# A change to a kernel

A Trainium2 kernel in Tile for eight cores. Each change is traced through the code before it is run; then its result is given, and at the end why.

## The inputs

From the reference program:

~~~python
kernel_name = 'mk_adj_ffn_d1_adj_256_592363'
~~~

The reference program's inputs, by name, type and shape, before any split over the cores:

~~~text
x: bfloat16 [2708, 256]
adj: bfloat16 [2708, 2708]
L0_gnn_gat_W: bfloat16 [3, 256, 256]
L0_gnn_gat_a: bfloat16 [3, 512, 1]
L0_gnn_edge_Wih: bfloat16 [768, 256]
L0_gnn_edge_Whh: bfloat16 [768, 256]
L0_gnn_edge_bih: bfloat16 [768]
L0_gnn_edge_bhh: bfloat16 [768]
L0_gnn_node_Wih: bfloat16 [768, 256]
L0_gnn_node_Whh: bfloat16 [768, 256]
L0_gnn_node_bih: bfloat16 [768]
L0_gnn_node_bhh: bfloat16 [768]
L0_ffn_Wr: bfloat16 [256, 8]
L0_ffn_br: bfloat16 [8]
L0_ffn_W1: bfloat16 [8, 256, 512]
L0_ffn_b1: bfloat16 [8, 512]
L0_ffn_W2: bfloat16 [8, 512, 256]
L0_ffn_b2: bfloat16 [8, 256]
L0_ffn_gamma: bfloat16 [256]
L0_ffn_beta: bfloat16 [256]
~~~

## The kernel

This version passes the check below. Lines that stand in the diff are not repeated here, as marked.

~~~python
import ml_dtypes
import numpy as np
import concourse.bass as bass
from concourse import mybir
from concourse.alu_op_type import AluOpType as OP
from concourse.masks import make_identity
from concourse.mybir import ActivationFunctionType as AF
N, H, NH, F, E = 2708, 256, 3, 512, 8
R = 340
NB = 22
RT = [(0, 128), (128, 128), (256, 84)]
BIG = 1e30
GROUP = [list(range(8))]
f32, bf = mybir.dt.float32, mybir.dt.bfloat16
UNITS = [(t, i, 128, [(i, 128 * t, 0, 128)]) for t in range(2) for i in range(NH)]
UNITS += [(2, 3, 126, [(0, 256, 0, 84), (1, 256, 84, 42)]), (3, 4, 126, [(1, 298, 0, 42), (2, 256, 42, 84)])]
def cb(b):
    return 128 * b if b < 21 else N - 128
def input_shard_spec():
    return {}
def _consts():
# ... lines 22 to 36 stand in the diff
    x, adj, out = ins["x"], ins["adj"], outs[0]
    AXX = mybir.AxisListType.X
    pid = nc.partition_id()
    last = pid // 7
    def within(e, lo, hi):
        return nc.s_assert_within(e, lo, hi, skip_runtime_bounds_check_because="pid is below 8")
    start = [within(pid * R + 128 * t - last * 12, 0, N - RT[t][1]) for t in range(3)]
# ... lines 44 to 50 stand in the diff
        tc.sbuf_pool(name="tmp", bufs=2) as tmp,
        tc.psum_pool(name="ps", bufs=4) as ps,
        tc.psum_pool(name="pg", bufs=2) as pg,
        tc.psum_pool(name="pa", bufs=1) as pa,
    ):
# ... lines 56 to 85 stand in the diff
        def rsqrt(dst, src, p, k):
            G.tensor_scalar(out=dst, in0=src, scalar1=1e-5, scalar2=None, op0=OP.add)
            G.tensor_tensor(out=dst, in0=dst, in1=nhalf[0:p, 0:k], op=OP.pow)
        def layer_stats(src, mvs, rs, k):
# ... lines 90 to 225 stand in the diff
        Y.dma_start(out=Wrb[:], in_=ins["L0_ffn_Wr"][:, :].rearrange("(h p) e -> p h e", p=128))
        brb = w.tile([128, E], bf, name="brb")
        Y.dma_start(out=brb[:], in_=ins["L0_ffn_br"][:].partition_broadcast(128))
        gbb = w.tile([128, 2, H], bf, name="gbb")
        Y.dma_start(out=gbb[:, 0], in_=ins["L0_ffn_gamma"][:].partition_broadcast(128))
        Y.dma_start(out=gbb[:, 1], in_=ins["L0_ffn_beta"][:].partition_broadcast(128))
        rm_d = np.zeros((8, 128, 3), ml_dtypes.bfloat16)
        for r in range(8):
            for t, (o, n) in enumerate(RT):
                for p in range(n):
                    rm_d[r, p, t] = 0.0 if (r == 7 and o + p < 12) else 1.0
        rmt = nc.inline_tensor(rm_d, name="rowmask")
        rmf = w.tile([128, 3], bf, name="rmf")
# ... lines 239 to 245 stand in the diff
        x2 = w.tile([128, 3, H], f32, name="x2")
        G.memset(x2[:, 2], 0.0)
        def neighbour_sum():
            for b_ in range(2):
                nsp = pa.tile([128, 512], f32, name=f"nsp{b_}", tag=["rz", "nn"][b_])
                for b in range(NB):
                    T.matmul(nsp[:, 0:R], lhsT=hb[:, b, 128 * b_ : 128 * b_ + 128], rhs=A_T[:, b], start=(b == 0), stop=(b == NB - 1))
                S.copy(nsT[:, b_], nsp[:, 0:R])
        def gru_prep():
            layer_stats(X6[:, 3:6], mv[:, 3:6], rstd[:, 3:6], 3)
            for t in range(3, 6):
                V.tensor_scalar(out=hh[:, t], in0=X6[:, t], scalar1=mv[:, t, 0:1], scalar2=rstd[:, t : t + 1], op0=OP.subtract, op1=OP.mult)
            tp = bank("tph", bf)
            for b_ in range(2):
                for t in range(3):
                    T.transpose(tp[:, 128 * (3 * b_ + t) : 128 * (3 * b_ + t) + 128], hh[:, 3 + t, 128 * b_ : 128 * b_ + 128], ident[:])
            S.copy(hT[:].rearrange("p a t c -> p (a t c)"), tp[:, 0:768])
            for k in range(4):
                for b_ in range(2):
                    tp = bank("tpg", bf)
                    for q in range(6):
                        T.transpose(tp[:, 128 * q : 128 * q + 128], gru[:, k, q, 128 * b_ : 128 * b_ + 128], ident[:])
                    S.copy(gT[:, k, b_], tp[:, 0:768])
        def gru_cell(k, t, inT, base, dst):
            o, n = RT[t]
            rz = pa.tile([128, 512], f32, name="rz", tag="rz")
            nn = pa.tile([128, 512], f32, name="nn", tag="nn")
            T.matmul(rz[0:n], lhsT=ones[0:2, 0:n], rhs=brow[:, k, 0], start=True, stop=False)
            T.matmul(nn[0:n], lhsT=ones[0:2, 0:n], rhs=brow[:, k, 1], start=True, stop=False)
            for b_ in range(2):
                T.matmul(rz[0:n], lhsT=hT[:, b_, t, 0:n], rhs=gT[:, 2 * k + 1, b_, 0:512], start=False, stop=False)
                T.matmul(nn[0:n, 256:512], lhsT=hT[:, b_, t, 0:n], rhs=gT[:, 2 * k + 1, b_, 512:768], start=False, stop=False)
            for b_ in range(2):
                T.matmul(rz[0:n], lhsT=inT(b_), rhs=gT[:, 2 * k, b_, 0:512], start=False, stop=(b_ == 1))
                T.matmul(nn[0:n, 0:256], lhsT=inT(b_), rhs=gT[:, 2 * k, b_, 512:768], start=False, stop=(b_ == 1))
            th = tmp.tile([128, 512], bf, name="th")
            S.activation(out=th[0:n], in_=rz[0:n], func=AF.Tanh, scale=0.5)
            u = tmp.tile([128, H], f32, name="u")
            V.scalar_tensor_tensor(out=u[0:n], in0=th[0:n, 0:256], scalar=1.0, in1=nn[0:n, 256:512], op0=OP.add, op1=OP.mult)
            V.scalar_tensor_tensor(out=u[0:n], in0=u[0:n], scalar=0.5, in1=nn[0:n, 0:256], op0=OP.mult, op1=OP.add)
            nt = tmp.tile([128, H], bf, name="nt")
            S.activation(out=nt[0:n], in_=u[0:n], func=AF.Tanh)
            zg = tmp.tile([128, H], bf, name="zg")
            V.tensor_scalar(out=zg[0:n], in0=th[0:n, 256:512], scalar1=0.5, scalar2=0.5, op0=OP.mult, op1=OP.add)
            dd = tmp.tile([128, H], bf, name="dd")
            V.tensor_tensor(out=dd[0:n], in0=hh[0:n, 3 + t], in1=nt[0:n], op=OP.subtract)
            V.tensor_tensor(out=dd[0:n], in0=dd[0:n], in1=zg[0:n], op=OP.mult)
            V.tensor_tensor(out=dd[0:n], in0=dd[0:n], in1=nt[0:n], op=OP.add)
            V.scalar_tensor_tensor(out=dst[0:n, t], in0=dd[0:n], scalar=dcol[0:n, t : t + 1], in1=base, op0=OP.mult, op1=OP.add)
        def edge_gru(t):
            o, n = RT[t]
            gru_cell(0, t, lambda b_: nsT[:, b_, o : o + n], X6[0:n, 3 + t], xe)
        mv2 = w.tile([128, 3, 2], f32, name="mv2")
        rs2 = w.tile([128, 3], f32, name="rs2")
        tf = xe
        tb = w.tile([128, 3, H], bf, name="tb")
        tT = w.tile([128, 2, 3, 128], bf, name="tT")
        rmb = w.tile([128, 3, 128], bf, name="rmb")
        G.tensor_copy(rmb[:], rmf[:].unsqueeze(2).broadcast_to([128, 3, 128]))
        def second_norm(t):
            layer_stats(x2[:, t : t + 1], mv2[:, t : t + 1], rs2[:, t : t + 1], 1)
            V.tensor_scalar(out=tb[:, t], in0=x2[:, t], scalar1=mv2[:, t, 0:1], scalar2=rs2[:, t : t + 1], op0=OP.subtract, op1=OP.mult)
            V.tensor_scalar(out=tf[:, t], in0=x2[:, t], scalar1=mv2[:, t, 0:1], scalar2=rs2[:, t : t + 1], op0=OP.subtract, op1=OP.mult)
            tp = bank("tpt", bf)
            for b_ in range(2):
                T.transpose(tp[:, 128 * b_ : 128 * b_ + 128], tb[:, t, 128 * b_ : 128 * b_ + 128], ident[:])
            S.copy(tT[:, :, t], tp[:, 0:256].rearrange("p (a c) -> p a c", a=2))
        GT = w.tile([128, NH, 2, R], bf, name="GT")
        esT = w.tile([128, 2, R], bf, name="esT")
# ... lines 315 to 353 stand in the diff
            gn = tmp.tile([128, H], bf, name="gn")
            S.activation(out=gn[0:n], in_=gp[0:n], func=AF.Copy, scale=iden[0:n, u : u + 1])
            gt = bank("gt", bf)
            for b_ in range(2):
                T.transpose(gt[:, 128 * b_ : 128 * b_ + n], gn[0:n, 128 * b_ : 128 * b_ + 128], ident[0:n, 0:n])
            gt3 = gt[:, 0:256].rearrange("p (a c) -> p a c", a=2)
            for i, r0, p0, m in parts:
                S.copy(GT[:, i, :, r0 : r0 + m], gt3[:, :, p0 : p0 + m])
        def node(t):
            o, n = RT[t]
            ep = bank("ep")
            ep3 = ep[:, 0:256].rearrange("p (a c) -> p a c", a=2)
            for a_ in range(2):
                for i in range(NH):
                    for b_ in range(2):
                        T.matmul(ep3[:, a_, 0:n], lhsT=gw[:, i, b_, 128 * a_ : 128 * a_ + 128], rhs=GT[:, i, b_, o : o + n], start=(i + b_ == 0), stop=(i + b_ == 3))
            S.mul(esT[:, :, o : o + n], ep3[:, :, 0:n], 1.0 / NH)
# ... lines 371 to 400 stand in the diff
        for e in range(E):
            Y.dma_start(out=W1[:, e], in_=ins["L0_ffn_W1"][e].rearrange("(h p) f -> p h f", p=128))
        for e in range(E):
            Y.dma_start(out=W2[:, e], in_=ins["L0_ffn_W2"][e].rearrange("(q p) d -> p q d", p=128))
        tpb = bank("tpb", bf)
        T.transpose(tpb[:, 0:32], b1q[:], ident[0:32, 0:32])
        b1T = w.tile([128, E, 4], f32, name="b1T")
# ... lines 408 to 414 stand in the diff
        for b_ in range(2):
            for t in range(3):
                T.matmul(csp[:, 128 * b_ : 128 * b_ + 128], lhsT=tb[:, t, 128 * b_ : 128 * b_ + 128], rhs=rmb[:, t], start=(t == 0), stop=(t == 2))
        csb = ov.tile([128, 2, 128], f32, name="csb", offset=46336)
        V.tensor_copy(csb[:].rearrange("p a c -> p (a c)"), csp[:, 0:256])
        lgp = bank("lgp")
        for b_ in range(2):
            T.matmul(lgp[:, 0:E], lhsT=csb[:, b_], rhs=Wr[:, b_], start=(b_ == 0), stop=(b_ == 1))
        lgs = w.tile([128, E], f32, name="lgs")
        V.tensor_copy(lgs[:], lgp[:, 0:E])
        lga = w.tile([128, 8, E], f32, name="lga")
        gather(lga[:], lgs[:], "R p f -> S p R f")
        tTf = tT[:].rearrange("p a t c -> p a (t c)")
        rt = w.tile([128, 16, 8], f32, name="rt")
        V.tensor_reduce(out=rt[:, 0], in_=lga[:].rearrange("p s e -> p e s"), axis=AXX, op=OP.add)
        V.scalar_tensor_tensor(out=rt[:, 1], in0=rt[:, 0], scalar=1.0 / N, in1=brb[:], op0=OP.mult, op1=OP.add)
        def softmax8(dst, src, c):
            V.tensor_reduce(out=rt[:, 10, c : c + 1], in_=src, axis=AXX, op=OP.max, negate=True)
            S.activation(out=dst, in_=src, func=AF.Exp, bias=rt[:, 10, c : c + 1], accum_out=rt[:, 11, c : c + 1])
            V.reciprocal(rt[:, 12, c : c + 1], rt[:, 11, c : c + 1])
            V.tensor_scalar(out=dst, in0=dst, scalar1=rt[:, 12, c : c + 1], scalar2=None, op0=OP.mult)
        softmax8(rt[:, 2], rt[:, 1], 0)
        cap = float(np.ceil(N * 1.25 / E))
        V.tensor_scalar(out=rt[:, 3], in0=rt[:, 2], scalar1=float(N), scalar2=cap, op0=OP.mult, op1=OP.max)
        V.reciprocal(rt[:, 4], rt[:, 3])
        V.scalar_tensor_tensor(out=rt[:, 5], in0=rt[:, 4], scalar=cap, in1=rt[:, 2], op0=OP.mult, op1=OP.mult)
        softmax8(rt[:, 6], rt[:, 5], 1)
        S.activation(out=warm[:], in_=rt[:, 6, 0:1], func=AF.Gelu)
        V.max(rt[:, 7], rt[:, 6])
        ix = w.tile([128, 8], mybir.dt.uint32, name="ix")
        V.max_index(ix[:], rt[:, 7], rt[:, 6])
        wt = w.tile([128, 4], f32, name="wt")
        V.tensor_tensor(out=wt[:, 0:1], in0=rt[:, 7, 0:1], in1=rt[:, 7, 1:2], op=OP.subtract)
        S.activation(out=wt[:, 1:2], in_=wt[:, 0:1], func=AF.Tanh, scale=0.5)
        V.tensor_scalar(out=wt[:, 2:3], in0=wt[:, 1:2], scalar1=0.5, scalar2=0.5, op0=OP.mult, op1=OP.add)
        V.tensor_scalar(out=wt[:, 3:4], in0=wt[:, 1:2], scalar1=-0.5, scalar2=0.5, op0=OP.mult, op1=OP.add)
        W1s = late[:, 0:2048].rearrange("p (k h f) -> p k h f", k=2, h=2)
        W2s = late[:, 2048:4096].rearrange("p (k q d) -> p k q d", k=2, q=4)
        b1s = w.tile([128, 2, 4], f32, name="b1s")
        b2s = w.tile([1, 2, H], bf, name="b2s")
        for k in range(2):
            ev = V.value_load(ix[0:1, k : k + 1], min_val=0, max_val=E - 1)
            V.tensor_copy(W1s[:, k].unsqueeze(1), W1[:, bass.ds(ev, 1)])
            V.tensor_copy(b1s[:, k].unsqueeze(1), b1T[:, bass.ds(ev, 1)])
            V.tensor_scalar(out=W2s[:, k].unsqueeze(1), in0=W2[:, bass.ds(ev, 1)], scalar1=wt[:, 2 + k : 3 + k], scalar2=None, op0=OP.mult)
            V.tensor_scalar(out=b2s[:, k].unsqueeze(1), in0=b2r[:, bass.ds(ev, 1)], scalar1=wt[0:1, 2 + k : 3 + k], scalar2=None, op0=OP.mult)
        yps = [pa.tile([128, 512], f32, name="yp0", tag="rz"), pa.tile([128, 512], f32, name="yp1", tag="nn")]
        yp = [yps[0][:, 0:256], yps[1][:, 0:256], pg.tile([128, H], f32, name="yp2", tag="g")[:]]
        hid = ov.tile([128, 2, 4, 384], bf, name="hid", offset=47360)
        for t, (o, n) in enumerate(RT):
            for k in range(2):
                T.matmul(yp[t][0:n], lhsT=ones[0:1, 0:n], rhs=b2s[:, k], start=(k == 0), stop=False)
        for k in range(2):
            for q in range(4):
                hp = bank("hp")
                for b_ in range(2):
                    T.matmul(hp[:, 0:R], lhsT=W1s[:, k, b_, 128 * q : 128 * q + 128], rhs=tTf[:, b_, 0:R], start=(b_ == 0), stop=(b_ == 1))
                S.activation(out=hid[:, k, q, 0:R], in_=hp[:, 0:R], func=AF.Gelu, bias=b1s[:, k, q : q + 1])
                for t, (o, n) in enumerate(RT):
                    T.matmul(yp[t][0:n], lhsT=hid[:, k, q, o : o + n], rhs=W2s[:, k, q], start=False, stop=(k == 1 and q == 3))
        fin = ov.tile([128, 3, H], bf, name="fin", offset=53504)
        G.memset(fin[:, 2], 0.0)
        yt = ov.tile([128, 3, H], f32, name="yt", offset=55040)
        mv3 = w.tile([128, 3, 2], f32, name="mv3")
        rs3 = w.tile([128, 3], f32, name="rs3")
        for t, (o, n) in enumerate(RT):
            G.tensor_tensor(out=x2[0:n, t], in0=x2[0:n, t], in1=gbb[0:n, 1], op=OP.add)
        oall = w.tile([128, 8, 3, H], bf, name="oall", tag="hall")
        for t, (o, n) in enumerate(RT):
            V.tensor_tensor(out=yt[0:n, t], in0=yp[t][0:n], in1=tf[0:n, t], op=OP.add)
            st6 = tmp.tile([128, 6], f32, name="stn")
            V.bn_stats(out=st6[0:n], in_=yt[0:n, t])
            V.bn_aggr(out=mv3[0:n, t], in_=st6[0:n])
            rsqrt(rs3[0:n, t : t + 1], mv3[0:n, t, 1:2], n, 1)
            V.tensor_scalar(out=yt[0:n, t], in0=yt[0:n, t], scalar1=mv3[0:n, t, 0:1], scalar2=rs3[0:n, t : t + 1], op0=OP.subtract, op1=OP.mult)
            V.tensor_tensor(out=yt[0:n, t], in0=yt[0:n, t], in1=gbb[0:n, 0], op=OP.mult)
            V.tensor_tensor(out=fin[0:n, t], in0=yt[0:n, t], in1=x2[0:n, t], op=OP.add)
        gather(oall[:].rearrange("p s t k -> p s (t k)"), fin[:].rearrange("p t k -> p (t k)"), "R p f -> S p R f")
        body = out[0 : 7 * R, :].rearrange("(s r) d -> r s d", r=R)
        for t, (o, n) in enumerate(RT):
            Y.dma_start(out=body[o : o + n], in_=oall[0:n, 0:7, t])
            skip = 12 if t == 0 else 0
            base = N - R + o
            S.dma_start(out=out[base + skip : base + n, :], in_=oall[skip:n, 7, t])
~~~

## The check

Each version is built for the chip and then run in the instruction-level simulator with its race detector on. The run must end, and the outputs must be finite and agree with the reference within bounds. A version can fail by a data race, a semaphore race, a deadlock, NaN or inf, wrong values, a read of memory that it has not written, or a refusal by the build. The simulator fills memory that was never written with NaN and refuses most reads of bytes that still belong to an earlier tile. Tile gives a tile its slot at its first write; tiles of one tag take their slots in the order in which the code first writes them, while other ready work may be reordered; a deadlock over slots is found when the kernel is built.

## Change 1, to the kernel above

~~~diff
--- before.py
+++ after.py
@@ -22,15 +22,23 @@
     c = np.zeros((128, 5 * 128 + 168), np.float32)
     for u in UNITS:
         for i, r0, p0, n in u[3]:
-            for row in (i, 3 + i):
-                c[row, 128 * u[1] + p0 : 128 * u[1] + p0 + n] = -1.0
+            for row in (i, 6 + i):
+                c[row, 128 * u[1] + p0 : 128 * u[1] + p0 + n] = 1.0
     for k, u in enumerate(UNITS[6:]):
         pat = c[:, 640 + 84 * k : 724 + 84 * k]
         pat[:] = 1.0
         for i, r0, p0, n in u[3]:
             for j in range(n):
                 pat[p0 + j, r0 - 256 + j] = 0.0
-    return c.astype(ml_dtypes.bfloat16)
+    d = np.zeros((128, 128 + 7), np.float32)
+    d[:, 0:128] = np.eye(128)
+    for g in range(4):
+        for i in range(3):
+            for l in range(2):
+                d[32 * g + 3 * l + i, 128 + i] = -1.0
+                d[32 * g + 6 + 3 * l + i, 128 + 3 + i] = -1.0
+        d[32 * g + 12, 128 + 6] = 1.0
+    return c.astype(ml_dtypes.bfloat16), d
 def kernel(tc, ins, outs):
     nc = tc.nc
     V, S, G, T, Y = nc.vector, nc.scalar, nc.gpsimd, nc.tensor, nc.sync
@@ -44,7 +52,7 @@
     start42 = within(pid * R + 298 - last * 12, 0, N - 42)
     lnst = [within(pid * 384 + 128 * t - last * (2688 + 128 * t - 2580), 0, N - 128) for t in range(3)]
     shift = within(12 - last * 12, 0, 12)
-    cblob_d = nc.inline_tensor(_consts(), name="cblob")
+    cblob_d, cblobf_d = (nc.inline_tensor(c, name=f"cblob{k}") for k, c in enumerate(_consts()))
     with (
         tc.sbuf_pool(name="w", bufs=1) as w,
         tc.sbuf_pool(name="ov", bufs=1) as ov,
@@ -56,30 +64,38 @@
         def bank(name, dt=f32):
             return ps.tile([128, 512 if dt == f32 else 1024], dt, name=name, tag="sc")
         X6 = w.tile([128, 6, H], bf, name="X6")
-        G.memset(X6[:, 5, :], 0.0)
         gw = w.tile([128, NH, 2, H], bf, name="gw")
-        Y.dma_start(out=gw[:], in_=ins["L0_gnn_gat_W"][:, :, :].rearrange("i (h p) g -> p i h g", p=128))
+        S.dma_start(out=gw[:], in_=ins["L0_gnn_gat_W"][:, :, :].rearrange("i (h p) g -> p i h g", p=128))
         aq = w.tile([12, 128], bf, name="aq")
-        Y.dma_start(out=aq[:], in_=ins["L0_gnn_gat_a"][:, :, :].rearrange("i (q p) o -> (i q) (p o)", p=128))
+        S.dma_start(out=aq[:], in_=ins["L0_gnn_gat_a"][:, :, :].rearrange("i (q p) o -> (i q) (p o)", p=128))
         for t in range(3):
-            S.dma_start(out=X6[:, t, :], in_=x[bass.ds(lnst[t], 128), :])
-        A_r = [w.tile([128, N], bf, name=f"A_r{t}") for t in range(4)]
+            Y.dma_start(out=X6[:, t, :], in_=x[bass.ds(lnst[t], 128), :])
+        A_r = [w.tile([128, N], bf, name=f"A_r{t}") for t in range(3)]
         for t, (o, n) in enumerate(RT):
             Y.dma_start(out=A_r[t][0:n, :], in_=adj[bass.ds(start[t], n), :])
         cbl = w.tile([128, 808], bf, name="cbl")
+        cblf = w.tile([128, 135], f32, name="cblf")
+        Y.dma_start(out=cblf[:], in_=cblobf_d[:, :])
         Y.dma_start(out=cbl[:], in_=cblob_d[:, :])
-        for t, (o, n) in enumerate(RT):
-            Y.dma_start(out=X6[0:n, 3 + t, :], in_=x[bass.ds(start[t], n), :])
+        identf, comb = cblf[:, 0:128], cblf[:, 128:135]
         ident = w.tile([128, 128], bf, name="ident")
         make_identity(nc, ident[:])
-        noti = w.tile([128, 128], bf, name="noti")
-        V.tensor_scalar(out=noti[:], in0=ident[:], scalar1=-1.0, scalar2=1.0, op0=OP.mult, op1=OP.add)
         ones = w.tile([128, 128], bf, name="ones")
         G.memset(ones[:], 1.0)
         nhalf = w.tile([128, 4], f32, name="nhalf")
         G.memset(nhalf[:], -0.5)
+        noti = w.tile([128, 128], bf, name="noti")
+        V.tensor_scalar(out=noti[:], in0=ident[:], scalar1=-1.0, scalar2=1.0, op0=OP.mult, op1=OP.add)
         warm = w.tile([128, 1], f32, name="warm")
         S.activation(out=warm[:], in_=ones[:, 0:1], func=AF.Exp)
+        esend = w.tile([12, 3 * (12 + R)], bf, name="esend")
+        vown = w.tile([128, 3, 26], bf, name="vown")
+        dcol = w.tile([128, 3], f32, name="dcol")
+        G.memset(vown[:, :, 12:13], 0.0)
+        G.memset(vown[:, :, 25:26], 1.0)
+        G.memset(dcol[:], 0.0)
+        G.memset(esend[:], 0.0)
+        G.memset(X6[:, 5, :], 0.0)
         mv = w.tile([128, 6, 2], f32, name="mv")
         rstd = w.tile([128, 6], f32, name="rstd")
         hh = w.tile([128, 6, H], bf, name="hh")
@@ -90,136 +106,174 @@
             st6 = tmp.tile([128, k, 6], f32, name=f"st{k}")
             for t in range(k):
                 V.bn_stats(out=st6[:, t], in_=src[:, t])
+            for t in range(k):
                 V.bn_aggr(out=mvs[:, t], in_=st6[:, t])
             rsqrt(rs, mvs[:, :, 1], 128, k)
-        layer_stats(X6[:, 0:3], mv[:, 0:3], rstd[:, 0:3], 3)
-        aqp = bank("aqp", bf)
-        T.transpose(aqp[:, 0:12], aq[:], ident[0:12, 0:12])
-        aT = w.tile([128, 12], bf, name="aT")
-        V.tensor_copy(aT[:], aqp[:, 0:12])
-        WT = ov.tile([128, NH, 2, 2, 128], bf, name="WT", offset=42240)
-        wt_flat = WT[:].rearrange("p i a b c -> p (i a b c)")
-        tpw = [bank(f"tpw{k}", bf) for k in range(2)]
-        k = 0
-        for i in range(NH):
-            for a_ in range(2):
-                for b_ in range(2):
-                    T.transpose(tpw[k // 8][:, 128 * (k % 8) : 128 * (k % 8) + 128], gw[:, i, b_, 128 * a_ : 128 * a_ + 128], ident[:])
-                    k += 1
-        S.copy(wt_flat[:, 0:1024], tpw[0][:])
-        V.tensor_copy(wt_flat[:, 1024:1536], tpw[1][:, 0:512])
-        xtp = bank("xtp", bf)
-        for t in range(3):
-            for b_ in range(2):
-                T.transpose(xtp[:, 128 * (2 * t + b_) : 128 * (2 * t + b_) + 128], X6[:, t, 128 * b_ : 128 * b_ + 128], ident[:])
-        xT = w.tile([128, 6, 128], bf, name="xT")
-        V.tensor_copy(xT[:], xtp[:, 0:768].rearrange("p (k c) -> p k c", k=6))
-        wap = bank("wap")
-        for b_ in range(2):
-            for i in range(NH):
-                for a_ in range(2):
-                    T.matmul(wap[:, 6 * b_ + i : 6 * b_ + i + 4 : 3], lhsT=WT[:, i, a_, b_], rhs=aT[:, 4 * i + a_ : 4 * i + a_ + 3 : 2], start=(a_ == 0), stop=(a_ == 1))
-        wahl = w.tile([128, 2, 12], bf, name="wahl")
-        wap3 = wap[:, 0:12].rearrange("p (b k) -> p b k", b=2)
-        V.tensor_copy(wahl[:, :, 0:6], wap3)
-        V.tensor_tensor(out=wahl[:, :, 6:12], in0=wap3, in1=wahl[:, :, 0:6], op=OP.subtract)
-        vp = bank("vp")
-        for t in range(3):
-            for b_ in range(2):
-                T.matmul(vp[:, 12 * t : 12 * t + 12], lhsT=xT[:, 2 * t + b_], rhs=wahl[:, b_], start=(b_ == 0), stop=(b_ == 1))
-        for b_ in range(2):
-            T.matmul(vp[:, 36:48], lhsT=ones[:], rhs=wahl[:, b_], start=(b_ == 0), stop=(b_ == 1))
-        vp4 = vp[:, 0:48].rearrange("p (t h k) -> p t h k", t=4, h=2)
-        vhi = w.tile([128, 4, 6], f32, name="vhi")
-        V.tensor_copy(vhi[:], vp4[:, :, 0])
-        vs4 = w.tile([128, 4, 6], f32, name="vs4")
-        V.tensor_tensor(out=vs4[:], in0=vp4[:, :, 1], in1=vhi[:], op=OP.add)
-        vf = w.tile([128, 3, 6], f32, name="vf")
-        V.tensor_tensor(out=vf[:], in0=mv[:, 0:3, 0:1].broadcast_to([128, 3, 6]), in1=vs4[:, 3:4].broadcast_to([128, 3, 6]), op=OP.mult)
-        V.tensor_tensor(out=vf[:], in0=vs4[:, 0:3], in1=vf[:], op=OP.subtract)
-        V.tensor_tensor(out=vf[:], in0=vf[:], in1=rstd[:, 0:3].unsqueeze(2).broadcast_to([128, 3, 6]), op=OP.mult)
-        vown = w.tile([128, 3, 26], bf, name="vown")
-        G.memset(vown[:, :, 12:13], 0.0)
-        G.memset(vown[:, :, 25:26], 1.0)
-        vfp = vf[:].rearrange("p t (s i) -> p t s i", s=2)
-        vo = vown[:, :, 0:12].rearrange("p t (s l i) -> p t s l i", s=2, l=2)
-        V.tensor_copy(vo[:, :, :, 0], vfp)
-        V.tensor_tensor(out=vo[:, :, :, 1], in0=vfp, in1=vo[:, :, :, 0], op=OP.subtract)
-        S.copy(vown[:, :, 13:19], vown[:, :, 6:12])
-        V.tensor_copy(vown[:, :, 19:25], vown[:, :, 0:6])
-        for t in range(3):
+        def norm_rows(t):
             V.tensor_scalar(out=hh[:, t], in0=X6[:, t], scalar1=mv[:, t, 0:1], scalar2=rstd[:, t : t + 1], op0=OP.subtract, op1=OP.mult)
-        vall = w.tile([128, 8, 3, 26], bf, name="vall")
-        hall = w.tile([128, 8, 3, H], bf, name="hall", tag="hall")
         def gather(dst, src, pat):
             with tc.collective(replica_groups=GROUP, shared_outs=[dst], sems=1) as cc:
                 inc = cc.remote_dma_broadcast_einops(dst, src, remote_sem=cc.sems[0], repeat=pat)
                 cc.wait_inc(cc.sems[0], 16, acquire=[dst])
-        gather(vall[:].rearrange("p s t k -> p s (t k)"), vown[:].rearrange("p t k -> p (t k)"), "R p f -> S p R f")
-        gather(hall[:].rearrange("p s t k -> p s (t k)"), hh[:, 0:3].rearrange("p t k -> p (t k)"), "R p f -> S p R f")
-        vb = vall[:].rearrange("p s t k -> p (s t) k")
-        hb = hall[:].rearrange("p s t k -> p (s t) k")
-        dcol = w.tile([128, 3], f32, name="dcol")
-        G.memset(dcol[:], 0.0)
-        dj = tmp.tile([128, 128], bf, name="dj")
         A_T = w.tile([128, NB, R], bf, name="A_T")
         P_T = ov.tile([128, NB, R], bf, name="P_T", offset=0)
         M_T = ov.tile([128, NB, R], bf, name="M_T", offset=14976)
         dup = 128 - (N - 21 * 128)
-        zp = pg.tile([128, 3, 13], f32, name="zp", tag="g")
-        V.memset(zp[:], 0.0)
-        for t, (o, n) in enumerate(RT):
+        CH = ((0, 8), (8, 8), (16, 6))
+        dj = w.tile([128, 128], bf, name="dj")
+        def adj_diag(t):
+            o, n = RT[t]
             dia = A_r[t][0:n, bass.ds(start[t], n)]
             V.tensor_tensor_reduce(out=dj[0:n, 0:n], in0=dia, in1=ident[0:n, 0:n], scale=1.0, scalar=0.0, op0=OP.mult, op1=OP.add, accum_out=dcol[0:n, t : t + 1])
             V.tensor_tensor(out=dia, in0=dia, in1=noti[0:n, 0:n], op=OP.mult)
-            for b0, nb in ((0, 8), (8, 8), (16, 6)):
-                tp = bank("tpa", bf)
-                tp3 = tp[:].rearrange("p (b c) -> p b c", b=8)
-                for b in range(b0, b0 + nb):
-                    T.transpose(tp3[:, b - b0, 0:n], A_r[t][0:n, cb(b) : cb(b) + 128], ident[0:n, 0:n])
-                S.copy(A_T[:, b0 : b0 + nb, o : o + n], tp3[:, 0:nb, 0:n])
-                V.tensor_scalar(out=P_T[:, b0 : b0 + nb, o : o + n], in0=tp3[:, 0:nb, 0:n], scalar1=0.0, scalar2=None, op0=OP.is_gt)
-                if b0 == 16:
-                    G.memset(A_T[0:dup, 21, o : o + n], 0.0)
-                    G.memset(P_T[0:dup, 21, o : o + n], 0.0)
-                V.tensor_scalar(out=M_T[:, b0 : b0 + nb, o : o + n], in0=A_T[:, b0 : b0 + nb, o : o + n], scalar1=0.0, scalar2=None, op0=OP.is_lt)
-        for t, (o, n) in enumerate(RT):
-            for b in range(NB):
-                T.matmul(zp[0:n, t], lhsT=P_T[:, b, o : o + n], rhs=vb[:, b, 0:13], start=(b == 0), stop=False)
-            for b in range(NB):
-                T.matmul(zp[0:n, t], lhsT=M_T[:, b, o : o + n], rhs=vb[:, b, 13:26], start=False, stop=(b == NB - 1))
-        zs = w.tile([128, 3, 2, 2, 3], f32, name="zs")
-        V.tensor_copy(zs[:].rearrange("p t s l i -> p t (s l i)"), zp[:, :, 0:12])
-        ef = w.tile([128, 3, 2, 3], f32, name="ef")
-        V.tensor_tensor(out=ef[:], in0=zs[:, :, :, 0], in1=zs[:, :, :, 1], op=OP.add)
-        V.scalar_tensor_tensor(out=ef[:], in0=ef[:], scalar=0.2, in1=ef[:], op0=OP.mult, op1=OP.max)
-        ehl = w.tile([128, 3, 2, 2, 3], bf, name="ehl")
-        V.tensor_copy(ehl[:, :, :, 0], ef[:])
-        V.tensor_tensor(out=ehl[:, :, :, 1], in0=ef[:], in1=ehl[:, :, :, 0], op=OP.subtract)
-        etp = bank("etp", bf)
-        for t in range(3):
-            T.transpose(etp[0:12, 128 * t : 128 * t + 128], ehl[:, t].rearrange("p s l i -> p (s l i)"), ident[:])
-        esend = w.tile([12, 12 + R], bf, name="esend")
-        G.memset(esend[:], 0.0)
-        V.tensor_copy(esend[:, bass.ds(shift, R)], etp[0:12, 0:R])
-        L = w.tile([12, 8, R], bf, name="L")
-        gather(L[:], esend[:, 12 : 12 + R], "R p f -> S p R f")
-        Lf = L[:].rearrange("p s c -> p (s c)")
+        def adj_T(t, c):
+            o, n = RT[t]
+            b0, nb = CH[c]
+            tp = bank("tpa", bf)
+            tp3 = tp[:].rearrange("p (b c) -> p b c", b=8)
+            for b in range(b0, b0 + nb):
+                T.transpose(tp3[:, b - b0, 0:n], A_r[t][0:n, cb(b) : cb(b) + 128], ident[0:n, 0:n])
+            dst = A_T[:, b0 : b0 + nb, o : o + n]
+            (V.tensor_copy if c == 2 else S.copy)(dst, tp3[:, 0:nb, 0:n])
+            if c == 2:
+                V.memset(A_T[0:dup, 21, o : o + n], 0.0)
+        def adj_masks(t, c, m_eng):
+            o, n = RT[t]
+            b0, nb = CH[c]
+            src = A_T[:, b0 : b0 + nb, o : o + n]
+            V.tensor_scalar(out=P_T[:, b0 : b0 + nb, o : o + n], in0=src, scalar1=0.0, scalar2=None, op0=OP.is_gt)
+            m_eng.tensor_scalar(out=M_T[:, b0 : b0 + nb, o : o + n], in0=src, scalar1=0.0, scalar2=None, op0=OP.is_lt)
+        zp = pg.tile([128, 512], f32, name="zp", tag="g")
+        def logits(cols, blocks=range(NB)):
+            for m, Z_T in enumerate((P_T, M_T)):
+                for b in blocks:
+                    j = b % 4
+                    T.matmul(zp[32 * j : 32 * j + 13, cols], lhsT=vb[:, b, 13 * m : 13 * m + 13], rhs=Z_T[:, b, cols], start=(m == 0 and b < 4), stop=(m == 1 and b + 4 >= NB), tile_position=(0, 32 * j))
+        vall = w.tile([128, 8, 3, 26], bf, name="vall")
+        hall = w.tile([128, 8, 3, H], bf, name="hall", tag="hall")
+        vb = vall[:].rearrange("p s t k -> p (s t) k")
+        hb = hall[:].rearrange("p s t k -> p (s t) k")
+        L = w.tile([12, 8, 24 + 3 * R], bf, name="L")
+        ENG = mybir.EngineType
+        with tc.manual_schedule(engines={ENG.PE, ENG.Activation, ENG.DVE}):
+            layer_stats(X6[:, 0:3], mv[:, 0:3], rstd[:, 0:3], 3)
+            aqp = bank("aqp", bf)
+            T.transpose(aqp[:, 0:12], aq[:], ident[0:12, 0:12])
+            WT = ov.tile([128, NH, 2, 2, 128], bf, name="WT", offset=42240)
+            wt_flat = WT[:].rearrange("p i a b c -> p (i a b c)")
+            tpw = [bank(f"tpw{k}", bf) for k in range(2)]
+            k = 0
+            for i in range(NH):
+                for a_ in range(2):
+                    for b_ in range(2):
+                        T.transpose(tpw[k // 6][:, 128 * (k % 6) : 128 * (k % 6) + 128], gw[:, i, b_, 128 * a_ : 128 * a_ + 128], ident[:])
+                        k += 1
+            aT = w.tile([128, 12], bf, name="aT")
+            V.tensor_copy(aT[:], aqp[:, 0:12])
+            S.copy(wt_flat[:, 0:768], tpw[0][:, 0:768])
+            V.tensor_copy(wt_flat[:, 768:1536], tpw[1][:, 0:768])
+            xtp = bank("xtp", bf)
+            for t in range(3):
+                for b_ in range(2):
+                    T.transpose(xtp[:, 128 * (2 * t + b_) : 128 * (2 * t + b_) + 128], X6[:, t, 128 * b_ : 128 * b_ + 128], ident[:])
+            xT = w.tile([128, 6, 128], bf, name="xT")
+            V.tensor_copy(xT[:], xtp[:, 0:768].rearrange("p (k c) -> p k c", k=6))
+            wap = bank("wap")
+            for b_ in range(2):
+                for i in range(NH):
+                    for a_ in range(2):
+                        T.matmul(wap[:, 6 * b_ + i : 6 * b_ + i + 4 : 3], lhsT=WT[:, i, a_, b_], rhs=aT[:, 4 * i + a_ : 4 * i + a_ + 3 : 2], start=(a_ == 0), stop=(a_ == 1))
+            wahl = w.tile([128, 2, 12], bf, name="wahl")
+            wap3 = wap[:, 0:12].rearrange("p (b k) -> p b k", b=2)
+            V.tensor_copy(wahl[:, :, 0:6], wap3)
+            V.tensor_tensor(out=wahl[:, :, 6:12], in0=wap3, in1=wahl[:, :, 0:6], op=OP.subtract)
+            adj_diag(0)
+            vp = bank("vp")
+            for t in range(3):
+                for b_ in range(2):
+                    T.matmul(vp[:, 12 * t : 12 * t + 12], lhsT=xT[:, 2 * t + b_], rhs=wahl[:, b_], start=(b_ == 0), stop=(b_ == 1))
+            for b_ in range(2):
+                T.matmul(vp[:, 36:48], lhsT=ones[:], rhs=wahl[:, b_], start=(b_ == 0), stop=(b_ == 1))
+            vp4 = vp[:, 0:48].rearrange("p (t h k) -> p t h k", t=4, h=2)
+            vhi = w.tile([128, 4, 6], f32, name="vhi")
+            V.tensor_copy(vhi[:], vp4[:, :, 0])
+            vs4 = w.tile([128, 4, 6], f32, name="vs4")
+            V.tensor_tensor(out=vs4[:], in0=vp4[:, :, 1], in1=vhi[:], op=OP.add)
+            vf = w.tile([128, 3, 6], f32, name="vf")
+            V.tensor_tensor(out=vf[:], in0=mv[:, 0:3, 0:1].broadcast_to([128, 3, 6]), in1=vs4[:, 3:4].broadcast_to([128, 3, 6]), op=OP.mult)
+            V.tensor_tensor(out=vf[:], in0=vs4[:, 0:3], in1=vf[:], op=OP.subtract)
+            V.tensor_tensor(out=vf[:], in0=vf[:], in1=rstd[:, 0:3].unsqueeze(2).broadcast_to([128, 3, 6]), op=OP.mult)
+            vfp = vf[:].rearrange("p t (s i) -> p t s i", s=2)
+            vo = vown[:, :, 0:12].rearrange("p t (s l i) -> p t s l i", s=2, l=2)
+            V.tensor_copy(vo[:, :, :, 0], vfp)
+            V.tensor_tensor(out=vo[:, :, :, 1], in0=vfp, in1=vo[:, :, :, 0], op=OP.subtract)
+            S.copy(vown[:, :, 13:19], vown[:, :, 6:12])
+            V.tensor_copy(vown[:, :, 19:25], vown[:, :, 0:6])
+            gather(vall[:].rearrange("p s t k -> p s (t k)"), vown[:].rearrange("p t k -> p (t k)"), "R p f -> S p R f")
+            for c in range(3):
+                adj_T(0, c)
+            adj_masks(0, 0, G)
+            adj_masks(0, 1, G)
+            adj_masks(0, 2, V)
+            for t in range(3):
+                norm_rows(t)
+            gather(hall[:].rearrange("p s t k -> p s (t k)"), hh[:, 0:3].rearrange("p t k -> p (t k)"), "R p f -> S p R f")
+            adj_diag(1)
+            for c in range(3):
+                adj_T(1, c)
+                adj_masks(1, c, V)
+            V.memset(zp[:], 0.0)
+            logits(slice(0, 256))
+            adj_diag(2)
+            for c in range(3):
+                adj_T(2, c)
+                adj_masks(2, c, V)
+            logits(slice(256, R))
+            zs = w.tile([128, R], f32, name="zs")
+            V.tensor_copy(zs[:], zp[:, 0:R])
+            ez = bank("ez")
+            ez3 = ez[:, 0:21].rearrange("p (t k) -> p t k", t=3)
+            V.memset(ez[:, 14:21], 0.0)
+            for t, (o, n) in enumerate(RT):
+                T.matmul(ez3[0:n, t], lhsT=zs[:, o : o + n], rhs=comb, start=True, stop=True)
+            nef = w.tile([128, 3, 6], f32, name="nef")
+            z6 = w.tile([128, 3, 6], f32, name="z6")
+            V.tensor_copy(z6[:], ez3[:, :, 0:6])
+            V.scalar_tensor_tensor(out=nef[:], in0=z6[:], scalar=0.2, in1=z6[:], op0=OP.mult, op1=OP.min)
+            ehl = w.tile([128, 3, 2, 6], bf, name="ehl")
+            V.tensor_copy(ehl[:, :, 0], nef[:])
+            V.tensor_tensor(out=ehl[:, :, 1], in0=nef[:], in1=ehl[:, :, 0], op=OP.subtract)
+            etp, etf = bank("etp", bf), bank("etf")
+            for t in range(3):
+                T.transpose(etf[0:6, 128 * t : 128 * t + 128], nef[:, t], identf)
+            for t in range(3):
+                T.transpose(etp[0:12, 128 * t : 128 * t + 128], ehl[:, t].rearrange("p l i -> p (l i)"), ident[:])
+            esf = esend[0:6, 12 + R :].bitcast(f32)
+            V.tensor_copy(esf[:, bass.ds(shift, R)], etf[0:6, 0:R])
+            V.tensor_copy(esend[:, bass.ds(shift, R)], etp[0:12, 0:R])
+            gather(L[:], esend[:, 12:], "R p f -> S p R f")
+        Lf = L[0:6, :, R + 24 :].bitcast(f32)
         gru = ov.tile([128, 4, 6, H], bf, name="gru", offset=29952)
         V.tensor_copy(gru[0:12, :, 0, 0:1], L[:, 0:4, 0:1])
+        ebs = [ov.tile([128, 8 * R], f32, name=f"eb{k}", offset=46336 + 10880 * k) for k in range(2)]
+        Ld = tc.dram_tile([6, 8 * R], f32, name="Ld")
+        Y.dma_start(out=Ld[:, :].rearrange("i (s c) -> i s c", s=8), in_=Lf)
+        def e_load(s, dst):
+            for i, r0, p0, m in next(u for u in UNITS if u[1] == s)[3]:
+                Y.dma_start(out=dst[p0 : p0 + m], in_=Ld[i, :].partition_broadcast(m))
+        for t, (o, n) in enumerate(RT):
+            Y.dma_start(out=X6[0:n, 3 + t, :], in_=x[bass.ds(start[t], n), :])
         for k, (g_, wn) in enumerate([("edge", "Wih"), ("edge", "Whh"), ("node", "Wih"), ("node", "Whh")]):
             Y.dma_start(out=gru[:, k], in_=ins[f"L0_gnn_{g_}_{wn}"][:, :].rearrange("(q p) f -> p q f", p=128))
         brow = w.tile([2, 2, 2, 512], bf, name="brow")
-        G.memset(brow[:], 0.0)
+        for k in range(2):
+            G.memset(brow[:, k, 1], 0.0)
         for k, g_ in enumerate(["edge", "node"]):
             bih, bhh = ins[f"L0_gnn_{g_}_bih"], ins[f"L0_gnn_{g_}_bhh"]
             for j, b_ in enumerate((bih, bhh)):
                 Y.dma_start(out=brow[j : j + 1, k, 0, :], in_=b_[0:512].unsqueeze(0))
                 Y.dma_start(out=brow[j : j + 1, k, 1, 256 * j : 256 * j + 256], in_=b_[512:768].unsqueeze(0))
-        V.tensor_copy(A_r[3][0:12, 0:1], L[:, 0, 0:1])
         Y.dma_start(out=A_r[2][84:126, :], in_=adj[bass.ds(start[2], 42), :])
-        Y.dma_start(out=A_r[3][0:42, :], in_=adj[bass.ds(start42, 42), :])
-        Y.dma_start(out=A_r[3][42:126, :], in_=adj[bass.ds(start[2], 84), :])
         b1q = w.tile([32, 128], bf, name="b1q")
         Y.dma_start(out=b1q[:], in_=ins["L0_ffn_b1"][:, :].rearrange("e (q p) -> (e q) p", p=128))
         Wrb = w.tile([128, 2, E], bf, name="Wrb")
@@ -239,7 +293,7 @@
         Y.dma_start(out=rmf[:], in_=rmt[bass.ds(pid, 1), :, :].squeeze(0))
         for t in range(2):
             V.tensor_scalar(out=A_r[t][:], in0=A_r[t][:], scalar1=0.0, scalar2=BIG, op0=OP.is_le, op1=OP.mult)
-        gT = ov.tile([128, 4, 2, 768], bf, name="gT", offset=68032)
+        gT = ov.tile([128, 4, 2, 768], bf, name="gT", offset=68096)
         hT = w.tile([128, 2, 3, 128], bf, name="hT")
         nsT = w.tile([128, 2, R], bf, name="nsT")
         xe = w.tile([128, 3, H], f32, name="xe")
@@ -315,39 +369,42 @@
         den = w.tile([128, 8], f32, name="den")
         iden = w.tile([128, 8], f32, name="iden")
         mcol = w.tile([128, 8], f32, name="mcol")
-        ebs = [ov.tile([128, N], f32, name=f"eb{k}", offset=46336 + 10848 * k) for k in range(2)]
         def e_broadcast(s, dst):
-            n = 128 if s < 3 else 126
-            for k, c0 in enumerate(range(0, N, 512)):
-                cn = min(512, N - c0)
+            for k in range(8):
                 eb = bank("eb")
-                T.matmul(eb[0:n, 0:cn], lhsT=cbl[0:12, 128 * s : 128 * s + n], rhs=Lf[:, c0 : c0 + cn], start=True, stop=True)
-                if s == 0 and k % 2:
-                    V.tensor_copy(dst[0:n, c0 : c0 + cn], eb[0:n, 0:cn])
-                else:
-                    S.copy(dst[0:n, c0 : c0 + cn], eb[0:n, 0:cn])
+                T.matmul(eb[:, 0:R], lhsT=cbl[0:12, 128 * s : 128 * s + 128], rhs=L[:, k, 0:R], start=True, stop=True)
+                (V.tensor_copy if k % 2 and s == 0 else S.copy)(dst[:, R * k : R * k + R], eb[:, 0:R])
         scs = [ov.tile([128, N], f32, name=f"sc{k}", offset=10848 * k) for k in range(2)]
-        def unit(u, eb, k):
+        Bts = [ov.tile([128, NB, 128], bf, name="Bt0", offset=21696), w.tile([128, NB, 128], bf, name="Bt1")]
+        ecs = [ov.tile([128, 6, 128], bf, name=f"ec{k}", offset=[27328, 42240][k]) for k in range(2)]
+        def ttr(u, eb, k):
             at, s, n, parts = UNITS[u]
-            sc = scs[k % 2]
-            V.tensor_tensor_reduce(out=sc[0:n], in0=eb[0:n], in1=A_r[at][0:n], scale=1.0, scalar=BIG / 10, op0=OP.add, op1=OP.min, accum_out=mcol[0:n, u : u + 1])
+            V.tensor_tensor_reduce(out=scs[k % 2][0:n], in0=eb[0:n, 0:N], in1=A_r[at][0:n], scale=1.0, scalar=BIG / 10, op0=OP.add, op1=OP.min, accum_out=mcol[0:n, u : u + 1])
+        def exps(u, k):
+            n = UNITS[u][2]
             Et = tmp.tile([128, N], bf, name="Et")
-            S.activation(out=Et[0:n], in_=sc[0:n], func=AF.Exp, scale=-1.0, bias=mcol[0:n, u : u + 1], accum_out=den[0:n, u : u + 1])
-            V.tensor_scalar(out=iden[0:n, u : u + 1], in0=den[0:n, u : u + 1], scalar1=1e-30, scalar2=None, op0=OP.max)
-            V.reciprocal(iden[0:n, u : u + 1], iden[0:n, u : u + 1])
-            Bt = tmp.tile([128, NB, 128], bf, name="Bt")
-            for c, (b0, nb) in enumerate(((0, 8), (8, 8), (16, 6))):
+            S.activation(out=Et[0:n], in_=scs[k % 2][0:n], func=AF.Exp, scale=-1.0, bias=mcol[0:n, u : u + 1], accum_out=den[0:n, u : u + 1])
+            return Et
+        def weigh(u, Et, k):
+            at, s, n, parts = UNITS[u]
+            Bt = Bts[k % 2]
+            for c, (b0, nb) in enumerate(CH):
                 tp = bank("tpe", bf)
                 tp3 = tp[:].rearrange("p (b c) -> p b c", b=8)
                 for b in range(b0, b0 + nb):
                     T.transpose(tp3[:, b - b0, 0:n], Et[0:n, cb(b) : cb(b) + 128], ident[0:n, 0:n])
                 src = tp3
                 if c == 2:
-                    ec = tmp.tile([128, 8, 128], bf, name="ec")
+                    ec = ecs[k % 2]
                     S.copy(ec[:, 0:nb, 0:n], tp3[:, 0:nb, 0:n])
                     src = ec
                 for i, r0, p0, m in parts:
                     (G if c == 2 else V).tensor_tensor(out=Bt[:, b0 : b0 + nb, p0 : p0 + m], in0=src[:, 0:nb, p0 : p0 + m], in1=A_T[:, b0 : b0 + nb, r0 : r0 + m], op=OP.mult)
+            V.tensor_scalar(out=iden[0:n, u : u + 1], in0=den[0:n, u : u + 1], scalar1=1e-30, scalar2=None, op0=OP.max)
+            V.reciprocal(iden[0:n, u : u + 1], iden[0:n, u : u + 1])
+            return Bt
+        def aggregate(u, Bt):
+            at, s, n, parts = UNITS[u]
             gp = pg.tile([128, H], f32, name="gp", tag="g")
             for b in range(NB):
                 T.matmul(gp[0:n], lhsT=Bt[:, b, 0:n], rhs=hb[:, b], start=(b == 0), stop=(b == NB - 1))
@@ -371,30 +428,41 @@
             gru_cell(1, t, lambda b_: esT[:, b_, o : o + n], xe[0:n, t], x2)
             second_norm(t)
         e_broadcast(0, ebs[0])
-        e_broadcast(1, ebs[1])
-        unit(0, ebs[0], 0)
-        neighbour_sum()
-        unit(1, ebs[1], 1)
-        e_broadcast(2, ebs[0])
-        gru_prep()
-        unit(2, ebs[0], 2)
-        edge_gru(0)
-        node(0)
-        unit(5, ebs[0], 3)
-        unit(4, ebs[1], 4)
-        e_broadcast(0, ebs[1])
-        edge_gru(1)
-        unit(3, ebs[1], 5)
-        e_broadcast(3, ebs[0])
-        for k, t in ((0, 2), (1, 3)):
+        order = [(0, 0), (1, 1), (2, 0), (5, 0), (4, 1), (3, 1), (6, 0), (7, 1)]
+        before = {1: [neighbour_sum], 2: [gru_prep], 3: [lambda: edge_gru(0), lambda: node(0)], 5: [lambda: edge_gru(1)], 6: [lambda: node(1)], 7: [lambda: edge_gru(2)]}
+        def mixed_mask(t):
             dia = A_r[t][0:126, bass.ds(start[2], 84)]
+            k = t - 2
             V.tensor_tensor(out=dia, in0=dia, in1=cbl[0:126, 640 + 84 * k : 724 + 84 * k], op=OP.mult)
             V.tensor_scalar(out=A_r[t][0:126], in0=A_r[t][0:126], scalar1=0.0, scalar2=BIG, op0=OP.is_le, op1=OP.mult)
-        node(1)
-        unit(6, ebs[0], 6)
-        edge_gru(2)
-        e_broadcast(4, ebs[1])
-        unit(7, ebs[1], 7)
+        Es, Bs = {}, {}
+        ttr(0, ebs[0], 0)
+        e_broadcast(1, ebs[1])
+        Es[0] = exps(0, 0)
+        for k in range(8):
+            if k < 7:
+                if k == 1:
+                    e_load(2, ebs[0])
+                if k == 2:
+                    A_Y = w.tile([128, N], bf, name="A_Y", tag="A_r0")
+                    Y.dma_start(out=A_Y[0:42, :], in_=adj[bass.ds(start42, 42), :])
+                    Y.dma_start(out=A_Y[42:126, :], in_=adj[bass.ds(start[2], 84), :])
+                    A_r.append(A_Y)
+                if k == 4:
+                    e_load(0, ebs[1])
+                    e_load(3, ebs[0])
+                    mixed_mask(2)
+                if k == 5:
+                    mixed_mask(3)
+                if k == 6:
+                    e_load(4, ebs[1])
+                ttr(order[k + 1][0], ebs[order[k + 1][1]], k + 1)
+            Bs[k] = weigh(order[k][0], Es[k], k)
+            if k < 7:
+                Es[k + 1] = exps(order[k + 1][0], k + 1)
+            aggregate(order[k][0], Bs[k])
+            for f in before.get(k + 1, []):
+                f()
         node(2)
         W1 = ov.tile([128, E, 2, F], bf, name="W1", offset=29952)
         W2 = ov.tile([128, E, 4, H], bf, name="W2", offset=0)
@@ -408,7 +476,7 @@
         V.tensor_copy(b1T[:], tpb[:, 0:32].rearrange("p (e q) -> p e q", e=E))
         Wr = w.tile([128, 2, E], f32, name="Wr")
         V.tensor_copy(Wr[:], Wrb[:])
-        late = ov.tile([128, 6144], bf, name="late", offset=68032)
+        late = ov.tile([128, 6144], bf, name="late", offset=68096)
         b2r = late[0:1, 4096:6144].rearrange("p (e d) -> p e d", e=E)
         Y.dma_start(out=b2r, in_=ins["L0_ffn_b2"][:, :].unsqueeze(0))
         csp = bank("csp")
~~~

### Trace

1. The diff, hunk by hunk.
 - `_consts`: selector rows become `(i, 6 + i)` with +1.0; a second f32 array `d` [128, 135] holds an identity and a combiner.
 - Names and loads: `cblob0/1`; `gw`, `aq` on S; `x` on Y; `A_r` shrinks to three tiles; `cblf` is added; memsets of `vown`, `dcol`, `esend` move early.
 - The front becomes `adj_diag/adj_T/adj_masks/logits` under `manual_schedule`. `zp` becomes a full bank of tag "g", with four column tiles.
 - `ez`, `etf`, `etp` use "sc" banks. `esend` is [12, 1056] and `L` [12, 8, 1044], with f32 data packed behind bf16.
 - DRAM tile `Ld`, `e_load`, later `X6[3:6]` loads, smaller `brow` memsets.
 - `ov` offsets: `ebs` 10880 B each, `gT`/`late` at 68096, `Bt0`, `ec0/1`.
 - `unit` splits into `ttr/exps/weigh/aggregate`; `A_Y` takes tag "A_r0".

2. Logit accumulation. `vb[:, b, 13*m : 13*m+13]` gives 13 output rows at partition 32j, j = b % 4. First trips: m=0, b=0..3 carry `start` once for each j. Middle: b=10, j=2, no flags. Last: m=1, b=18..21 carry `stop` for j=2,3,0,1. Could four open groups in one bank clear each other? The Trainium skill (PSUM) gives the zero region as the bank times the 32-partition quadrants written, so each j has its own. Different column tiles may share a bank. The second call, columns 256:340, clears bits only; the finished columns 0:256 keep their data. Rows 13..31 of each quadrant come from `V.memset(zp[:], 0.0)`, so `zs` reads no unwritten word.

3. Combiner. Rows of `vown[0:12]` run s, l, i: 6s+3l+i. `d` puts -1 at 3l+i into column i and at 6+3l+i into column 3+i, summing hi, lo and the four groups. `ez3` is then -e. min(0.2z, z) with z = -e is -leaky(e), so the old minus sign in `cbl` correctly turns to +1. `ehl` is (l, six), so hi is row i and lo is row 6+i, matching `for row in (i, 6 + i)`.

4. `ez` coverage. Tile t=2 writes rows 0:84 of columns 14:21. `V.memset(ez[:, 14:21], 0.0)` precedes it, and a start flag clears bits, not bytes. `z6` reads all 128 rows: written. `zs`, `comb`, `nef`, `identf` are all f32 and the f32 transpose lands in f32 `etf`, so dtypes match. `nef` takes both inputs from SBUF `z6`, so no instruction reads two PSUM tensors.

5. Packing arithmetic. `esend[0:6, 352:]` is 704 bf16, or 352 f32; the byte offset 704 and row 2112 divide by 4. With shift 12, `esf` 12:352 is filled; core 7 has shift 0 and fills 0:340. The send is 1056-12 = 1044 = 24+3·340. f32 element 12 sits at bf16 376, which is L index 364 = R+24, and 1044-364 = 680 = 340 f32. The step between s is 2088 B, divisible by 4. Core 7 sends nodes 2380..2707 plus 12 memset zeros, so flat columns 0:2708 line up. Everything sent was memset first.

6. Can f32 halves read as bf16 be NaN patterns? Yes, a low half may be. The gather is a copy, and the only arithmetic reads of `L` are `L[:, k, 0:R]`, `L[:, 0:4, 0:1]` and the f32 view. The printed lines hold no numeric use of those halves; whether a finiteness test looks at a copied bf16 view is not shown. It remains a small risk.

7. Slots under a fixed order. Tag "sc" has four: aqp, tpw0, tpw1, xtp; then wap, vp and the first tpa each need a freed slot: aqp is freed by `V.tensor_copy(aT...)`, tpw0 by `S.copy`, and tpw1 by V's copy into `wt_flat`. V reaches aT, WT, xT and `wahl` without needing wap's successor. `vp` waits on `wahl`, before `adj_diag(0)` on V, which needs only DMA data and constants. S's `vown` copy waits on V's `vo`, ahead of the tpa copies. V's copy for c == 2 comes ahead of the masks that read it. PE waits for `vall` at `logits`, while V's path to `vown` never waits on PE after vp. No cycle. Banks: 4 + 2 + 2 = 8.

8. Masks. `A_T[0:dup, 21]`, dup = 108, is zeroed on V before both masks, so P and M are zero there. `G` masks read SBUF `A_T`, legal for GpSimd. P and M of tiles 0 and 1 cover columns 0:256 before the first `logits`.

9. `ov` map in bytes: P_T 0–14960, M_T 14976–29936, gru 29952–42240, WT 42240–45312, eb0 46336–57216, eb1 57216–68096, gT 68096–80384. Later sc0 0–10832, sc1 10848–21680, Bt0 21696–27328, ec0 27328–28864, ec1 42240–43776. Concurrent tiles are disjoint; Bt0 and ec0 replace dead M_T, ec1 dead WT. W1 29952–46336 stops at eb0's start and replaces gru and ec1. In `w`, L grows by 11264 B and Bt1 adds 5632, while A_r3 (5416) goes, and in `tmp` two Bt slots (11264) and two ec slots (4096) go. With `cblf`, `esend`, `zs` and `dj` the net is slightly down.

10. The unit pipeline. Order: 0(eb0,i0), 1(eb1,i1), 2(eb0,i2), 5(eb0,i2), 4(eb1,i1), 3(eb1,i0), 6(eb0), 7(eb1). `e_load(2)` at k=1 follows `ttr(0)`. At k=4, eb1's last reader is unit 4 (traced at k=3) and eb0's is unit 5 (k=2). At k=6, eb1's last reader is unit 3 (k=4). Each load is traced after the last read and before the next, so the tracked dependencies carry it. `Ld` is written in f32 from rows 0..5, and row i is s=0, i. For s=3 the parts fill 0:84 and 84:126, all that n=126 reads.

11. `A_Y`. Does any line read A_r0 after A_Y takes its slot? Units 0, 1, 2 use at=0; the last, order[2], is traced at k=1, while A_Y appears at k=2. Its index is 3, as unit 7 and `mixed_mask(3)` at k=5 need, and DMAs cover rows 0:126. `mixed_mask(2)` at k=4 precedes unit 6 at k=5. That the old tile's tag equals its name is not printed.

12. Node timing. `node(0)` runs after aggregates k=0..2 (units 0,1,2); `node(1)` after k=5 (units 5,4,3); `node(2)` after k=7. `edge_gru(t)` precedes `node(t)` each time. `neighbour_sum` precedes `gru_prep`, and `gru_prep` precedes the first cell. `iden` is computed in `weigh`, before `aggregate`.

13. `brow`: only `[:, k, 1]` is memset; `[:, k, 0]` gets 512 columns in both rows by DMA. `X6[:, 5]` rows 84:128 keep the early zero. Both close.

14. Weighing. No fault follows from the lines. The riskiest new access is the packed f32 part of `L` read through `Ld`; the offset R+24 and the `esend` memset close it. Left over are the bf16 view of f32 bits and the unseen rules of the manual order. The forecast is a pass.

Verdict before the run: it passes the check (chance of passing: 77 in 100).

### Result

The version produced NaN or inf.

~~~text
concourse.bass_interp.WorkerFailure: Worker process crashed during simulation: 1 (exit code 1), 6 (exit code 1)
Worker 1 raised bass_rust.NonfiniteError: esend_150 has 10 nan elements, 0.07982120051085569%
(The other workers' errors are in this exception's `raised`, and on stderr.)
~~~

## Trying a fix

Step 6 found this hazard and left it as a small risk. The reported 10 NaN elements at 0.0798 percent give 12528 = 12 * 1044, exactly the bf16 source `esend[:, 12:]`; low halves of the packed f32 values fail there. The repair can send both parts under a dtype that keeps each f32 whole.

~~~diff
--- before.py
+++ after.py
@@ -252,5 +252,5 @@
             V.tensor_copy(esf[:, bass.ds(shift, R)], etf[0:6, 0:R])
             V.tensor_copy(esend[:, bass.ds(shift, R)], etp[0:12, 0:R])
-            gather(L[:], esend[:, 12:], "R p f -> S p R f")
+            gather(L[:].bitcast(f32), esend[:, 12:].bitcast(f32), "R p f -> S p R f")
         Lf = L[0:6, :, R + 24 :].bitcast(f32)
         gru = ov.tile([128, 4, 6, H], bf, name="gru", offset=29952)
~~~

The views become [12, 8, 522] and [12, 522] in f32 over the same bytes; offset 24 and row lengths 2088 and 2112 divide by 4, and the packed part begins at an even bf16 index. A pair of finite bf16 values reads as a finite f32, because its exponent is the upper one's. Later reads of `L` use matching dtypes. The risks are the cast destination's tracking and a later fault hidden so far in the unit pipeline. Chance of passing: 82 in 100.

The patched version passed the check.

The run confirms that the gather passes once both operands are read as f32, and that no later fault was hidden; the patched version was not run on a chip. The same bytes go to the same places, so the patch only quiets the check. It gives up no overlap and no part of the change, and the packed layout stays.

## Why change 1 failed

The rule, inferred from the message's element count and from the patched run, is that the simulator tests the broadcast's source in the dtype of the access pattern, whatever the bytes stand for. A low half is mantissa bits, and about 1 in 256 has the all-ones exponent of bf16: 6 × 340 words give roughly 8 per core. Before the change `esend` held only the rounded `ehl` values and zeros.

On a chip nothing would be harmed; only the checker objects.

The trace in hindsight. Step 6 asked the right question, "Can f32 halves read as bf16 be NaN patterns? Yes", then closed on "The gather is a copy" and left it as "a small risk". It noted that whether a copied bf16 view is tested was not shown, rated the risk small all the same, and made no count. The check lists "NaN or inf" as a failure without limiting it to the outputs. With 2040 packed float32 words per core, a NaN was nearly certain on some core.

Step 5's offsets hold, and the patched version relies on them: the same divisions by 4 that allow the f32 view of the packed part allow one of the whole row. Step 14 named the packed part of `L` as the riskiest access and closed it with the offset and the memset, which say nothing about bit patterns. It kept "the bf16 view of f32 bits" as left over, yet held that "No fault follows from the lines" and forecast a pass; that conclusion is false.

To carry over. When a change packs float32 data into a bf16 tile, check every instruction that reads those bytes under the bf16 dtype, copies and broadcasts included, and estimate how many low halves form a NaN; reading the whole row as f32 avoids it when the upper bf16 of each remaining pair is finite.
